# A change to a kernel

A Trainium2 kernel in raw Bass. Each change is traced through the code before it is run; then its result is given, and at the end why.

## The inputs

From the reference program:

~~~python
kernel_name = 'mk_gnn_preln_d2_gnn_r64_61bb0b'
~~~

The reference program's inputs, by name, type and shape:

~~~text
x: float32 [10000, 512]
src: int32 [15000]
dst: int32 [15000]
L0_gnn_W_l: float32 [3, 512, 512]
L0_gnn_W_r: float32 [3, 512, 512]
L0_gnn_b: float32 [3, 512]
L0_gnn_ln_g: float32 [3, 512]
L0_gnn_ln_b: float32 [3, 512]
L1_gnn_Ws_self: float32 [3, 512, 512]
L1_gnn_Ws_neigh: float32 [3, 512, 512]
L1_gnn_bs: float32 [3, 512]
~~~

## The kernel

This version passes the check below. Parts that the changes do not touch are left out, as marked.

~~~python
import concourse.bass as bass
from concourse import mybir
from contextlib import ExitStack
F32 = mybir.dt.float32
F32R = mybir.dt.float32r
BF16 = mybir.dt.bfloat16
I32 = mybir.dt.int32
ALU = mybir.AluOpType
ACT = mybir.ActivationFunctionType
AX = mybir.AxisListType
ds = bass.ds
P = 128
LN_EPS = 1e-5
def build_gnn(nc, x, src, dst, W_l, W_r, b0, ln_g, ln_b, Ws_self, Ws_neigh, b1, out):
    N, D = x.shape
    E = src.shape[0]
    KC = D // P
    LA, LB = W_l.shape[0], Ws_self.shape[0]
    L = LA + LB
    QUAD = 4
# ... lines 21 to 25 left out
    EC = E // EP
    CB = max(b for b in range(1, 7) if EC % (2 * b) == 0)
# ... lines 28 to 41 left out
    H = [nc.dram_tensor(f"h{l}", (rows_of[l] + 1, D), F32, kind="Internal").ap() for l in range(L)]
    x1_dram = nc.dram_tensor("x1", (NP, D), F32, kind="Internal").ap()
    ctx = ExitStack()
    with ctx:
        def sb(name, shape, dt):
            return ctx.enter_context(nc.sbuf_tensor(name, shape, dt))
        def sem(name):
            return ctx.enter_context(nc.semaphore(name))
        banks = [ctx.enter_context(nc.psum_tensor(f"bank{i}", [P, 512], F32)) for i in range(8)]
        N_CONSTS = 12
        A_COUNT = 2
        A_MID = A_COUNT + 2
        ROWS = 4
        GROUPS = NQ // ROWS
        assert NQ % ROWS == 0 and 2 * A_COUNT == ROWS and 2 * A_MID == 2 * ROWS
        STEPS = EC // (2 * A_COUNT * CB)
        assert EC == 2 * A_COUNT * CB * STEPS and NQ == 4 + 4 * (NQ // 2 - A_MID - 2)
# ... lines 59 to 70 left out
        zero_row = sb("zero_row", [1, D], F32)
        eps = sb("eps", [P, 1], F32)
        rank1 = sb("rank1", [P, K], F32)
        bias = sb("bias", [P, L, D], F32)
        gain = sb("gain", [P, LA, D], F32)
        shift = sb("shift", [P, LA, D], F32)
        bsum = sb("bsum", [P, LA], F32)
        G = sb("G", [P, QUAD, D], F32)
# ... lines 79 to 82 left out
        wspare, wspare_r = two_views("wspare", [P, 2, KC, D])
        wsum = sb("wsum", [P, 2 * KC], F32)
        wneg = sb("wneg", [P, 2 * KC], F32)
        OUT = sb("OUT", [P, QUAD, D], F32)
        wraw, wraw_r = two_views("wraw", [P, 2, KC, D])
        W, Wr = two_views("W", [P, 4, KC, D])
# ... lines 89 to 98 left out
        Y = sb("Y", [P, QUAD, D], F32)
# ... lines 100 to 106 left out
        work = sb("work", [P, 5, D], F32)
        HB, T1, T2, SQ = work[:, 0:2, :], work[:, 2, :], work[:, 3, :], work[:, 4, :]
# ... lines 109 to 130 left out
        edge_id = edges_b[:, :, 3].bitcast(I32)
        edge_dw = edges_b[:, :, 1:3]
        unit_i = sb("unit_i", [1, 2, NT], I32)
        stage_c = sb("stage_c", [P, LG, 2], I32)
        X = sb("X", [P, QUAD, KC, P], F32)
        XR = sb("XR", [P, QUAD, D], F32)
        xhi = sb("xhi", [P, 2, KC, P], F32R)
        xlo = sb("xlo", [P, 2, KC, P], F32R)
        vhi = sb("vhi", [P, KC, P], F32R)
        vlo = sb("vlo", [P, KC, P], F32R)
        stat = sb("stat", [P, 2, 4], F32)
        mvb = sb("mvb", [P, 2, QUAD, 6], F32)
        mv = sb("mv", [P, 2, QUAD, 2], F32)
        ms = sb("ms", [P, 2, 3, QUAD], F32)
        ystat = sb("ystat", [P, QUAD, 6], F32)
        flat_x = X[:, :, :, :].rearrange("p q c k -> p (q c k)")
        flat_xr = XR[:, :, :].rearrange("p q d -> p (q d)")
        flat_y = Y[:, :, :].rearrange("p q d -> p (q d)")
        ctab = flat_xr[:, 0:4 * EK].rearrange("p (c t) -> p c t", t=4)
        c_i = flat_xr[:, 4 * EK:8 * EK].bitcast(I32).rearrange("p (k c) -> p k c", k=4)
        c_f = flat_xr[:, 8 * EK:16 * EK].rearrange("p (k c) -> p k c", k=8)
        bk_eq = flat_x[:, 0:QUAD * EK].rearrange("p (b c) -> p b c", b=QUAD)
        bk_cum = flat_x[:, QUAD * EK:2 * QUAD * EK].rearrange("p (b c) -> p b c", b=QUAD)
        ones_row = flat_x[:, 2 * QUAD * EK:3 * QUAD * EK]
        bk_sum = flat_x[:, 3 * QUAD * EK:3 * QUAD * EK + EK]
        put_i = flat_x[:, 3 * QUAD * EK + EK:3 * QUAD * EK + 2 * EK].bitcast(I32)
        looked = flat_x[:, 3 * QUAD * EK + 2 * EK:3 * QUAD * EK + 2 * EK + 32 * LG] \
            .rearrange("p (c e t) -> p c e t", c=LG, e=2)
# ... lines 159 to 164 stand in the diff
        gstage = sb("gstage", [P, QUAD], I32)
        mstage = sb("mstage", [P, QUAD], I32)
        V = sb("V", [P, D], F32)
        wcen = [T1, T2, SQ, V[:, :]]
        XG = sb("XG", [P, 2, D], F32)
        XS = sb("XS", [P, 2, P], F32)
        stage_i = sb("stage_i", [P, QUAD], I32)
        xstage_i = sb("xstage_i", [P, 2], I32)
        xstage_f = sb("xstage_f", [P, 4], F32)
        astage = sb("astage", [P, 2 * QUAD], I32)
        pads_set = sem("pads_set")
        edges_loaded = sem("edges_loaded")
        consts_made = sem("consts_made")
        consts_cast = sem("consts_cast")
        dve_chain = sem("dve_chain")
        next_built = sem("next_built")
        next_stored = sem("next_stored")
        zero_rows = sem("zero_rows")
        cnt_built = sem("cnt_built")
        cnt_used = sem("cnt_used")
        cnt_done = sem("cnt_done")
        cnt_link = sem("cnt_link")
        nodes_counted = sem("nodes_counted")
        nodes_based = sem("nodes_based")
        tab_built = sem("tab_built")
        tab_stored = sem("tab_stored")
        perm_link = sem("perm_link")
        perm_built = sem("perm_built")
# ... lines 193 to 204 left out
        pm_staged = sem("pm_staged")
        pm_loaded = sem("pm_loaded")
        pm_done = sem("pm_done")
        free_chain = sem("free_chain")
        look_staged = sem("look_staged")
        look_loaded = sem("look_loaded")
        look_done = sem("look_done")
        buck_link = sem("buck_link")
        buck_counted = sem("buck_counted")
        buck_based = sem("buck_based")
        buck2_link = sem("buck2_link")
        edge_zeroed = sem("edge_zeroed")
        edge_placed = sem("edge_placed")
        put_staged = sem("put_staged")
        put_stored = sem("put_stored")
        edges_back = sem("edges_back")
        tables_ready = sem("tables_ready")
        vecs_loaded = sem("vecs_loaded")
        wraw_loaded = sem("wraw_loaded")
        w_summed = sem("w_summed")
        w_turned = sem("w_turned")
        w_copied = sem("w_copied")
        w_mean = sem("w_mean")
        w_centred = sem("w_centred")
        w_high = sem("w_high")
        w_low = sem("w_low")
        quads_ready = sem("quads_ready")
# ... lines 232 to 237 stand in the diff
        a_stored = [sem(f"a_stored{b}") for b in range(ROWS)]
        x_staged = sem("x_staged")
        y_staged = sem("y_staged")
        y_loaded = [sem(f"y_loaded{j}") for j in range(QUAD)]
        x1_ready = sem("x1_ready")
        x1_stored = [sem(f"x1_stored{j}") for j in range(QUAD)]
        y_mean = sem("y_mean")
        y_squared = sem("y_squared")
        y_rstd = sem("y_rstd")
        y_std = sem("y_std")
        y_norm = sem("y_norm")
        x0_loaded = [sem(f"x0_loaded{j}") for j in range(QUAD)]
        x_loaded = [sem(f"x_loaded{j}") for j in range(QUAD)]
        x1_loaded = [sem(f"x1_loaded{j}") for j in range(QUAD)]
        out_stored = [sem(f"out_stored{j}") for j in range(QUAD)]
        xt_ready = sem("xt_ready")
        xhi_ready = sem("xhi_ready")
        xlo_ready = sem("xlo_ready")
        xr_ready = sem("xr_ready")
        h_ready = sem("h_ready")
        hb_ready = sem("hb_ready")
        sq_ready = sem("sq_ready")
        std_ready = sem("std_ready")
        rstd_ready = sem("rstd_ready")
        h_scaled = sem("h_scaled")
        h_shifted = sem("h_shifted")
        out_ready = sem("out_ready")
# ... lines 265 to 295 left out
        def wait_alone(eng, name, value):
            eng.wait_ge(name, value)
            eng.sem_inc(waits_passed[eng.engine.name], 1)
# ... lines 299 to 318 left out
        def heavy_quads(eng, qh, others):
            with eng.Fori(0, others) as h:
                yield within(qh + h, 0, NQ - 2), h
            yield NQ - 1, others
        def is_last(q):
            return isinstance(q, int) and q == NQ - 1
# ... lines 325 to 361 left out
        def _(sp):
            def load_rows(b, row):
                sp.dma_start(rows_in_place[b], x[ds(row, QUAD * P), :].rearrange("(p c) d -> p c d", c=QUAD)).then_inc(a_loaded[b], 16)
            def store_rows(s, b, row):
                wait_alone(sp, a_out, QUAD * (s + 1))
                sp.dma_start(H[0][ds(row, QUAD * P), :].rearrange("(p c) d -> p c d", c=QUAD), rows_in_place[b]).then_inc(a_stored[b], 16)
# ... lines 368 to 371 left out
            for b in range(ROWS):
# ... lines 373 to 383 left out
            for l in range(LA):
                sp.dma_start(bias[:, l, :], b0[l, :].partition_broadcast(P)).then_inc(vecs_loaded, 16)
                sp.dma_start(gain[:, l, :], ln_g[l, :].partition_broadcast(P)).then_inc(vecs_loaded, 16)
                sp.dma_start(shift[:, l, :], ln_b[l, :].partition_broadcast(P)).then_inc(vecs_loaded, 16)
            for l in range(LB):
                sp.dma_start(bias[:, LA + l, :], b1[l, :].partition_broadcast(P)).then_inc(vecs_loaded, 16)
            sp.wait_ge(consts_made, N_CONSTS)
            for l in range(L):
                sp.dma_start(H[l][rows_of[l]:rows_of[l] + 1, :], zero_row[:, :]).then_inc(zero_rows, 16)
                if l:
                    sp.dma_start(H[l][TOP - P:TOP, :].rearrange("p (a d) -> p a d", a=2),
                                 zeros[:, 0:D // 2].unsqueeze(1).broadcast_to([P, 2, D // 2])).then_inc(zero_rows, 16)
            store_rows(0, 0, 0)
            def store_and_load(g):
                for b in range(ROWS):
                    s = ROWS * g + b + 1
                    store_rows(s, (b + 1) % ROWS, QUAD * P * s)
                    wait_alone(sp, a_stored[b], 16 * g + 16)
                    load_rows(b, QUAD * P * (s + ROWS - 1) if not isinstance(g, int) or b < ROWS - 1 else N - QUAD * P)
            with sp.Fori(0, GROUPS - 2) as g:
                store_and_load(g)
            store_and_load(GROUPS - 2)
            for s in range(NQ - ROWS + 1, NQ - 1):
                store_rows(s, s % ROWS, QUAD * P * s)
            sp.wait_ge(a_stored[(NQ - 2) % ROWS], 16 * GROUPS)
            store_rows(NQ - 1, ROWS - 1, N - QUAD * P)
            def load_tile(l, q, j):
# ... lines 411 to 415 left out
                if (l - 1 if isinstance(q, int) and q == 0 else l) < LA:
# ... lines 417 to 437 left out
            for l in range(L):
# ... lines 439 to 448 left out
                def quad(q, loads=False):
                    for j in range(QUAD):
# ... lines 451 to 457 left out
                        elif j < QUAD - 1:
                            store(l, q - 1 if isinstance(q, int) else within(q - 1, 0, NQ - 3), j + 1)
                        else:
                            store(l, q, 0)
                if l < L - 1:
                    with sp.Fori(1, NQ - 3) as q:
# ... lines 464 to 470 left out
                else:
                    with sp.Fori(1, NQ - 2) as q:
# ... lines 473 to 491 left out
        def _(pool):
            nc.gpsimd.memset(src_w[:, :], 0).then_inc(pads_set, 1)
            nc.gpsimd.memset(dst_w[:, :], FAR).then_inc(pads_set, 1)
            nc.gpsimd.iota(diff_i[:, :], [[1, P]], 0, -1).then_inc(consts_made, 1)
            nc.gpsimd.iota(iota_i[:, :], [[1, CH]], 0, 0).then_inc(consts_made, 1)
            nc.gpsimd.iota(nid_i[:, :], [[1, NT]], 0, NT).then_inc(consts_made, 1)
            nc.gpsimd.memset(ones[:, :], 1.0).then_inc(consts_made, 1)
            nc.gpsimd.memset(zeros[:, :], 0.0).then_inc(consts_made, 1)
            nc.gpsimd.memset(eps[:, :], LN_EPS).then_inc(consts_made, 1)
            nc.gpsimd.memset(zero_row[:, :], 0.0).then_inc(consts_made, 1)
            nc.gpsimd.memset(unit_i[:, :, :], 0).then_inc(consts_made, 1)
            nc.gpsimd.memset(stage_c[:, :, :], 0).then_inc(consts_made, 1)
            nc.gpsimd.memset(ntab[:, :, :], 0.0).then_inc(consts_made, 1)
            nc.gpsimd.memset(pos_node_i[:, :], 0).then_inc(consts_made, 1)
            nc.gpsimd.memset(pos_read_i[:, :], 0).then_inc(consts_made, 1)
            assert N_CONSTS == 12
# ... lines 508 to 535 left out
            with pool.If(general > 0):
                pool.wait_ge(tab_stored, 16)
                pool.wait_ge(edges_loaded, 64)
                for b in range(ROWS):
                    pool.wait_ge(a_stored[b], 16 * GROUPS)
# ... lines 541 to 543 left out
                with pool.Fori(0, EK // LG) as g:
# ... lines 545 to 558 left out
                with pool.Fori(0, EK // LG) as g:
# ... lines 560 to 607 left out
            def look(q, h):
# ... lines 609 to 617 left out
                with pool.If(q < qm):
                    rounds, past = (rounds0, 0) if isinstance(h, int) else rounds_of(pool, q)
                    with pool.Fori(0, rounds) as k:
# ... lines 621 to 657 left out
            def later_neighbours(l, q, slots, past, rounds):
                with pool.If(rounds > 1):
                    with pool.Fori(1, rounds) as k:
# ... lines 661 to 669 left out
            def begin_at_once(l):
# ... lines 671 to 673 left out
                with pool.If(rounds0 > 0):
                    for j in range(QUAD):
                        second_neighbour(l, qh, 0, j, 0)
                    with pool.If(rounds0 > 1):
                        with pool.Fori(1, rounds0) as k:
# ... lines 679 to 685 left out
            def light_quads(l):
# ... lines 687 to 711 left out
                with pool.If(plain_quads > 0):
                    with pool.Fori(0, plain_quads) as q:
                        plain(within(q, 0, NQ - 1))
                with pool.If(qh >= LEAD):
# ... lines 716 to 720 left out
                    else:
                        with pool.Fori(0, 2) as h:
# ... lines 723 to 727 left out
                    with pool.If(rounds0 > 1):
                        with pool.Fori(1, rounds0) as k:
# ... lines 730 to 734 left out
                    with pool.If(rounds0 < K - 1):
                        with pool.Fori(0, K - 1 - rounds0) as k:
# ... lines 737 to 743 left out
            def gather_units(l, q, h, j):
                if j % 2:
                    return
                with pool.If(general > 0):
# ... lines 748 to 750 left out
                    with pool.Fori(0, within(units + units_too, 1, 2 * (E // UNIT + 1))) as k:
# ... lines 752 to 758 left out
                        for c in range(2):
                            pool.indirect_dma_start(
                                out=XG[:, c, :], out_offset=None, in_=H[l],
# ... lines 762 to 793 left out
            def scatter_out(q, j, later):
                n = QUAD * q + j
                if not isinstance(q, int):
# ... lines 797 to 818 left out
            def heavy_steps(l):
# ... lines 820 to 822 left out
                with pool.Fori(0, nh) as h:
# ... lines 824 to 862 left out
            for b in range(ROWS):
                pool.wait_ge(a_stored[b], 16 * GROUPS)
            pool.wait_ge(pos_ready, 1)
            for l in range(L):
# ... lines 867 to 877 left out
                else:
                    begin_at_once(l)
                    begun(l)
                    if l == 1:
                        with pool.Fori(1, nh) as h:
# ... lines 883 to 893 left out
        def _(pe):
# ... lines 895 to 898 left out
            with pe.Fori(0, EC // (2 * CB)) as i:
# ... lines 900 to 912 left out
            def permute():
                perm = banks[1][:, 0:NT]
                mm(perm, zeros[:, 0:P], zeros[:, 0:NT], start=True, stop=False, skip_group_check=True)
                with pe.Fori(0, NQ // 2) as i:
# ... lines 917 to 966 left out
            def sum_edges(l, q, h, j):
                with pe.If(general > 0):
# ... lines 969 to 974 left out
                    with pe.Fori(0, units) as k:
# ... lines 976 to 978 left out
                        for c in range(2):
                            last = mm(psV[:, :], XS[:, c, :], XG[:, c, :], start=False, stop=False, skip_group_check=True)
# ... lines 981 to 983 left out
            def turn_v(l, q, h, j):
                pe.wait_ge(v_ready, QUAD * (l * nh + h) + j + 1 + V_CREDIT)
                for c in range(KC):
                    last = nc.tensor.transpose(psVT[:, c * P:(c + 1) * P], V[:, c * P:(c + 1) * P], ident[:, :])
# ... lines 988 to 1027 left out
            for l in range(L):
                pe.wait_ge(w_low, 8 * l + KC)
                with pe.If(qh > 0):
                    with pe.Fori(0, qh) as q:
# ... lines 1032 to 1043 left out
        def _(act):
            def split_weights():
                for m in range(2):
                    for c in range(KC):
                        act.wait_ge(w_turned, KC * m + c + 1)
                        if m:
                            act.wait_ge(w_low, c + 1)
                        nc.scalar.activation(wcen[c], banks[4 + c][:, :], ACT.Copy,
                                             accum_out=wsum[:, c:c + 1]).then_inc(w_copied, 1)
                    for c in range(KC):
                        act.wait_ge(w_centred, KC * m + c + 1)
                        nc.scalar.copy(w_part(0, 2 * m)[:, c, :], wcen[c]).then_inc(w_high, 1)
            def copy_next_weights(l, first):
                for k in (first, first + 1):
                    act.wait_ge(w_turned, 8 * l + k + 1)
                    nc.scalar.activation(w_full(l, 1 - k // KC)[:, k % KC, :], banks[6 + k % 2][:, :], ACT.Copy,
                                         accum_out=wsum[:, k:k + 1]).then_inc(w_copied, 1)
            def high_next_weights(l, m, chunks):
                for c in chunks:
                    full = w_full(l, m)[:, c, :]
                    high = w_part(l, 2 * m)[:, c, :]
                    if l < LA:
                        k = KC * (1 - m) + c
                        act.wait_ge(w_mean, 2 + 3 * (l - 1) + (1 if m else 2 + c // 2))
                        nc.scalar.activation(high, full, ACT.Identity, bias=wneg[:, k:k + 1]).then_inc(w_high, 1)
                    else:
                        act.wait_ge(w_summed, l + 1)
                        nc.scalar.copy(high, full).then_inc(w_high, 1)
            act.wait_ge(edges_loaded, 64)
            for k in range(K):
# ... lines 1074 to 1093 stand in the diff
            act.sem_inc(out_ready, OUT_CREDIT)
            act.sem_inc(xr_ready, XR_CREDIT)
            act.sem_inc(y_std, LAG)
            act.sem_inc(y_squared, LAG)
            for j in range(QUAD):
                act.sem_inc(out_stored[j], 16)
            def split(l, q, j):
                n = (l * NQ + q) * QUAD + j
                act.wait_ge(xt_ready, n + 1)
                b = parity(l, q, j)
                act.wait_ge(h_ready, (n if ends(q, j) else n + 1) + H_CREDIT - 2)
                nc.scalar.copy(xhi[:, b, :, :].rearrange("p c k -> p (c k)"), psT[b][:, :]).then_inc(xhi_ready, count(q, j))
                if l < LA:
                    if l < LA - 1:
                        act.wait_ge(out_ready, n + 1)
                    else:
                        act.wait_ge(out_ready, l * NT + j + 1)
                        act.wait_ge(x1_ready, QUAD * q + j + 1)
                    nc.scalar.copy(XR[:, j, :], X[:, j, :, :].rearrange("p c k -> p (c k)")).then_inc(xr_ready, count(q, j))
                    if l == 0 and not is_last(q):
                        nc.scalar.copy(gstage[:, j:j + 1], pos_read_i[:, ds(QUAD * q + QUAD + j, 1)]).then_inc(x_staged, 1)
            def own_part(l, q, h, j):
                hn = QUAD * (l * nh + h) + j
                if l == 0 and j == 0:
                    wait_alone(act, tabs_done, h + 1)
                act.wait_ge(*x_in(l, q, j))
                wait_alone(act, v_ready, (hn if ends(q, j) else hn + 1) + V_CREDIT - T_CREDIT)
                nc.scalar.activation(T[:, parity(l, q, j), :], X[:, j, :, :].rearrange("p c k -> p (c k)"), ACT.Copy,
                                     scale=own_t[:, ds(QUAD * q + j, 1)]).then_inc(t_ready, count(q, j))
            def normalise_x1(l, q, j):
                act.wait_ge(y_norm, QUAD * q + j + 1 + LAG)
                act.wait_ge(out_stored[j], 16 * ((LA - 1) * turns(j) + q) + 16)
                nc.scalar.activation(OUT[:, j, :], Y[:, j, :], ACT.Relu, bias=ystat[:, j, 5:6],
                                     scale=ystat[:, j, 4:5]).then_inc(out_ready, count(q, j))
            def x1_root(l, q, j):
                act.wait_ge(y_mean, QUAD * q + j + 1 + LAG)
                nc.scalar.activation(SQ, Y[:, j, :], ACT.Square, bias=ystat[:, j, 1:2],
                                     accum_out=ystat[:, j, 2:3]).then_inc(y_squared, count(q, j))
                act.wait_ge(y_squared, QUAD * q + j + 1 + LAG)
                nc.scalar.activation(ystat[:, j, 3:4], ystat[:, j, 2:3], ACT.Sqrt,
                                     bias=eps[:, 0:1], scale=1.0 / D).then_inc(y_std, count(q, j))
            def back(l, q, j):
# ... lines 1136 to 1138 left out
                if l < LA:
                    nc.scalar.activation(SQ, HB[:, b, :], ACT.Square,
                                         accum_out=stat[:, b, 0:1]).then_inc(sq_ready, count(q, j))
                    act.wait_ge(sq_ready, n + 1)
                    nc.scalar.activation(stat[:, b, 1:2], stat[:, b, 0:1], ACT.Sqrt,
                                         bias=eps[:, 0:1], scale=1.0 / D).then_inc(std_ready, count(q, j))
# ... lines 1145 to 1156 left out
            def tile(l, q, j, h=None):
                weights_next = h is not None and is_last(q) and l < L - 1
                turned_next = weights_next and l + 1 < LA
                coming = following(l, q, j)
                if h is None:
# ... lines 1162 to 1177 left out
                if h is not None and coming:
# ... lines 1179 to 1191 left out
            for l in range(L):
                with act.If(qh > 0):
                    with act.Fori(0, qh) as q:
# ... lines 1195 to 1208 left out
        def _(dve):
# ... lines 1210 to 1219 left out
            dve.wait_ge(consts_made, N_CONSTS)
            v.tensor_copy(nid[:, :], nid_i[:, :])
            v.tensor_copy(iota_b[:, :], iota_i[:, 0:P])
            v.tensor_copy(iota[:, :], iota_i[:, :])
            link(v.tensor_copy(diff[:, :], diff_i[:, :]))
            v.tensor_scalar(ident[:, :], diff[:, :], 0.0, None, ALU.is_equal)
            v.tensor_scalar(rank1[:, :], iota[:, 0:K], 1.0, None, ALU.add)
            v.tensor_scalar(real[:, :], nid[:, :], float(N), None, ALU.is_lt)
            v.tensor_scalar(below[:, :], diff[:, :], 0.0, None, ALU.is_gt).then_inc(consts_cast, 1)
            sf, df, af, bf, ns_e, self_e, e1, e2, snf, dnf = (e_f[:, k, :] for k in range(10))
            dve.wait_ge(edges_loaded, 64)
            v.tensor_copy(sf, src_w[:, 0:EC])
            link(v.tensor_copy(df, dst_w[:, 0:EC]))
            link(v.tensor_scalar(e1, df, 1.0 / NT, 0.5 / NT - 0.5, ALU.mult, ALU.add))
            link(v.tensor_copy(e_i[:, :], e1))
            v.tensor_tensor(self_b[:, :], sf, df, ALU.is_equal)
            link(v.tensor_copy(af, e_i[:, :]))
            v.tensor_tensor(self_e, sf, df, ALU.is_equal)
            link(v.scalar_tensor_tensor(bf, af, -float(NT), df, ALU.mult, ALU.add))
            link(v.tensor_scalar(e1, bf, float(NT), None, ALU.is_ge))
            link(v.scalar_tensor_tensor(e1, bf, 0.0, e1, ALU.is_lt, ALU.subtract))
            v.tensor_tensor(da_b[:, :], af, e1, ALU.subtract)
            link(v.scalar_tensor_tensor(db_b[:, :], e1, float(NT), bf, ALU.mult, ALU.add))
            def count_step(i, b):
                if not isinstance(i, int) or i > 1:
                    dve.wait_ge(cnt_used, i - 1)
                cols = ds(i * CB, CB)
                v.tensor_tensor(oh_b[:, b, :, 0, :], bc_out(iota_b[0:EP, 0:NT], CB), bc_in(db_b[:, cols], NT),
                                ALU.is_equal).then_inc(cnt_link, 1)
                v.tensor_tensor(oh_a[:, b, :, :], bc_out(iota_b[0:EP, :], CB), bc_in(da_b[:, cols], P), ALU.is_equal)
# ... lines 1250 to 1280 stand in the diff
            link(v.tensor_copy(dnf, dst_w[:, 1:EC + 1]))
            v.tensor_tensor(e2, dnf, df, ALU.is_lt)
            link(v.tensor_tensor(e1, snf, dnf, ALU.is_equal))
            link(v.tensor_tensor(e1, self_e, e1, ALU.is_gt))
            link(v.tensor_tensor(snf, dnf, df, ALU.is_equal))
            link(v.tensor_tensor(e1, e1, snf, ALU.mult))
            link(v.tensor_tensor(e1, e1, e2, ALU.max))
            v.tensor_reduce(nsm[0:EP, 21:22], e1, AX.X, ALU.add)
            for i in range(1, A_COUNT):
# ... lines 1290 to 1300 stand in the diff
            v.tensor_scalar(two, ns, 1.5, None, ALU.is_ge)
            v.tensor_scalar(three, ns, 2.5, None, ALU.is_ge)
            link(v.scalar_tensor_tensor(heavy, ns, 0.5, t1, ALU.is_gt, ALU.max))
            link(v.tensor_tensor(heavy, heavy, real[:, :], ALU.mult))
            v.tensor_reduce(nsm[:, 22:23], ns, AX.X, ALU.max)
            v.tensor_tensor_scan(hcum, ones[:, 0:NT], heavy, 0.0, ALU.mult, ALU.add)
            v.tensor_tensor_scan(bcum, ones[:, 0:NT], two, 0.0, ALU.mult, ALU.add)
# ... lines 1308 to 1316 stand in the diff
            link(v.tensor_copy(nsm[:, 0:10], banks[3][:, 0:10]))
            link(v.tensor_scalar(nsm[:, 10:11], nsm[:, 4:5], -1.0, float(TOP), ALU.mult, ALU.add))
            v.tensor_tensor(nsm[:, 18:19], nsm[:, 10:11], nsm[:, 5:6], ALU.add)
            v.tensor_tensor(nsm[:, 11:12], nsm[:, 6:7], nsm[:, 5:6], ALU.subtract)
            v.tensor_scalar(nsm[:, 12:13], nsm[:, 6:7], -1.0, None, ALU.mult)
            v.tensor_tensor(nsm[:, 19:20], nsm[:, 10:11], nsm[:, 6:7], ALU.add)
            v.tensor_tensor(nsm[:, 13:14], nsm[:, 8:9], nsm[:, 9:10], ALU.add)
            v.scalar_tensor_tensor(hcum, hcum, nsm[:, 0:1], heavy, ALU.add, ALU.subtract)
            v.scalar_tensor_tensor(bcum, bcum, nsm[:, 1:2], two, ALU.add, ALU.subtract)
            link(v.scalar_tensor_tensor(ccum, ccum, nsm[:, 2:3], three, ALU.add, ALU.subtract))
            v.tensor_scalar(nsm[:, 14:15], nsm[:, 13:14], 0.5, None, ALU.is_lt)
            link(v.scalar_tensor_tensor(first, fcum, nsm[:, 3:4], cntf, ALU.add, ALU.subtract))
            v.tensor_scalar(first_i[:, :], first, float(E - 1), None, ALU.min).then_inc(first_ready, 1)
            v.scalar_tensor_tensor(t1, nid[:, :], float(TOP), hcum, ALU.is_lt, ALU.mult)
            link(v.scalar_tensor_tensor(t0, hcum, 2.0, bcum, ALU.mult, ALU.subtract))
            link(v.scalar_tensor_tensor(t0, t0, nsm[:, 18:19], nid[:, :], ALU.add, ALU.subtract))
            link(v.tensor_tensor(pos, nid[:, :], t1, ALU.subtract))
            link(v.tensor_tensor(t0, t0, heavy, ALU.mult))
            v.scalar_tensor_tensor(t1, bcum, 2.0, ccum, ALU.mult, ALU.subtract)
            link(v.tensor_tensor(pos, pos, t0, ALU.add))
            link(v.scalar_tensor_tensor(t1, t1, nsm[:, 11:12], hcum, ALU.add, ALU.subtract))
            link(v.tensor_tensor(t1, t1, two, ALU.mult))
            v.scalar_tensor_tensor(t0, ccum, 2.0, bcum, ALU.mult, ALU.subtract)
            link(v.tensor_tensor(pos, pos, t1, ALU.add))
            link(v.scalar_tensor_tensor(t0, t0, nsm[:, 12:13], three, ALU.add, ALU.mult))
            link(v.tensor_tensor(pos, pos, t0, ALU.add))
            v.tensor_scalar(t1, pos, float(TOP), -2.0 * P, ALU.is_ge, ALU.mult)
# ... lines 1344 to 1356 stand in the diff
            v.tensor_copy(ntab[:, :, 1], inv)
# ... lines 1358 to 1364 stand in the diff
                link(v.tensor_scalar(out, small_i[0:1, 1:2], float(most), None, ALU.min))
            top, lead, n_lead, more, multi, any_m, q_m, n_m, t_two, t_three, again, n_two, n_three = (
# ... lines 1367 to 1373 stand in the diff
            link(v.tensor_scalar(n_lead, lead, -1.0, float(NQ), ALU.mult, ALU.add))
            v.tensor_copy(scal_i[0:1, 0:1], lead)
            v.tensor_copy(scal_i[0:1, 5:6], n_lead)
            v.tensor_scalar(scal_i[0:1, 8:9], lead, -1.0, float(NQ - 1), ALU.mult, ALU.add)
            link(v.tensor_scalar(more, top, -1.0, 0.0, ALU.add, ALU.max))
            link(v.tensor_tensor(more, more, regular, ALU.mult))
            v.tensor_scalar(any_m, more, 0.5, None, ALU.is_gt)
            quad_of(multi, n_two, 9, NQ)
            link(v.tensor_tensor(q_m, multi, any_m, ALU.mult))
            v.tensor_copy(scal_i[0:1, 2:3], q_m)
            quad_of(t_three, n_three, 9, NQ)
            link(v.tensor_scalar(again, more, -1.0, 0.0, ALU.add, ALU.max))
            v.tensor_scalar(rt[0:1, 0, :], iota[0:1, 0:NQ], q_m, None, ALU.is_lt)
            link(v.tensor_scalar(rt[0:1, 1, :], iota[0:1, 0:NQ], t_three, again, ALU.is_lt, ALU.mult))
            link(v.tensor_tensor(rt[0:1, 2, :], rt[0:1, 0, :], rt[0:1, 1, :], ALU.add))
            link(v.scalar_tensor_tensor(rt[0:1, 2, :], iota[0:1, 0:NQ], lead, rt[0:1, 2, :], ALU.is_ge, ALU.mult))
            link(v.tensor_tensor_scan(rt[0:1, 3, :], ones[0:1, 0:NQ], rt[0:1, 2, :], 0.0, ALU.mult, ALU.add))
            v.memset(rnd_i[0:1, :, NQ:NQ + 1], 0)
            v.tensor_tensor(rnd_i[0:1, 1, 0:NQ], rt[0:1, 3, :], rt[0:1, 2, :], ALU.subtract)
            v.tensor_copy(scal_i[0:1, 3:4], rt[0:1, 3, NQ - 1:NQ])
            link(v.scalar_tensor_tensor(rt[0:1, 4, :], iota[0:1, 0:NQ], lead, rt[0:1, 2, :], ALU.is_equal, ALU.mult))
            v.tensor_reduce(scal_f[0:1, 13:14], rt[0:1, 4, :], AX.X, ALU.add)
            link(v.tensor_tensor(rt[0:1, 5, :], rt[0:1, 2, :], rt[0:1, 4, :], ALU.subtract))
            v.tensor_scalar(prev_i[0:1, :], iota[0:1, 0:NQ], -1.0, 0.0, ALU.add, ALU.max)
            v.tensor_copy(rnd_i[0:1, 0, 0:NQ], rt[0:1, 5, :])
            v.tensor_copy(scal_i[0:1, 6:7], scal_f[0:1, 13:14])
            link(v.tensor_scalar(n_m, lead, float(LEAD) - 0.5, float(-LEAD), ALU.is_gt, ALU.mult))
# ... lines 1401 to 1404 left out
            def weights():
                dve.wait_ge(wraw_loaded, 32 * KC)
                v.tensor_tensor(wraw[:, 1, :, :].rearrange("p c n -> p (c n)"),
                                wraw[:, 1, :, :].rearrange("p c n -> p (c n)"),
                                wraw[:, 0, :, :].rearrange("p c n -> p (c n)"), ALU.add).then_inc(w_summed, 1)
                for m in range(2):
                    i = KC * m
                    dve.wait_ge(w_copied, i + KC)
                    v.tensor_scalar(wneg[:, 0:KC], wsum[:, 0:KC], -1.0 / D, None, ALU.mult).then_inc(w_mean, 1)
                    dve.wait_ge(w_mean, m + 1)
                    for c in range(KC):
                        v.tensor_scalar(wcen[c], wcen[c], wneg[:, c:c + 1], None,
                                        ALU.add).then_inc(w_centred, 1)
                    for c in range(KC):
                        dve.wait_ge(w_high, i + c + 1)
                        v.tensor_tensor(w_part(0, 2 * m + 1)[:, c, :], wcen[c], w_part(0, 2 * m)[:, c, :].bitcast(F32),
                                        ALU.subtract).then_inc(w_low, 1)
            weights()
            def perm_step(i, b):
                if not isinstance(i, int) or i > 1:
                    dve.wait_ge(perm_used, i - 1)
                cols = ds(i * QUAD, QUAD)
                oh = perm_oh[:, b, :, :]
                v.tensor_tensor(oh[:, :, P:], bc_out(iota[:, 0:NT], QUAD), bc_in(qt_f[:, 0, cols], NT),
                                ALU.is_equal).then_inc(perm_link, 1)
                v.tensor_tensor(oh[:, :, 0:P], bc_out(iota[:, 0:P], QUAD), bc_in(qt_f[:, 1, cols], P), ALU.is_equal)
                dve.wait_ge(perm_link, i + 1)
# ... lines 1432 to 1446 stand in the diff
            v.tensor_copy(pos_node_i[:, 0:NT], banks[1][:, 0:NT])
            link(v.tensor_copy(pos_f[:, :], banks[1][:, 0:NT]))
            v.tensor_scalar(pos_read_i[:, 0:NT], pos_f[:, :], float(N - 1), None, ALU.min).then_inc(pos_ready, 1)
            dve.wait_ge(vecs_loaded, 16 * (3 * LA + LB))
            link(v.tensor_reduce(bsum[:, :], bias[:, 0:LA, :], AX.X, ALU.add))
            link(v.tensor_scalar(bsum[:, :], bsum[:, :], -1.0 / D, None, ALU.mult))
            for l in range(LA):
                link(v.tensor_scalar(bias[:, l, :], bias[:, l, :], bsum[:, l:l + 1], None, ALU.add))
            general = is_general(dve)
            qh, nh = first_heavy(dve)
            others = other_heavy(dve)
            qm, rounds_all = first_multi(dve)
            freed = [0]
            def link2(ins):
                freed[0] += 1
                ins.then_inc(free_chain, 1)
                dve.wait_ge(free_chain, freed[0])
            with dve.If(general > 0):
                c_bk, c_lo, c_pl, c_ph, c_pos, c_ok, c_put, _c = (c_f[:, k, :] for k in range(8))
                for b in range(ROWS):
                    dve.wait_ge(a_stored[b], 16 * GROUPS)
                v.memset(cnt_pb[:, :], 0.0)
                v.memset(ones_row[:, :], 1.0)
                link2(v.memset(c_ok, 0.0))
                link2(v.tensor_copy(c_ok[0:EP, :], ns_e))
                dve.wait_ge(look_done, EK // LG)
                link2(v.tensor_copy(c_i[:, 0, :], ctab[:, :, 2]))
# ... lines 1474 to 1485 left out
                with dve.Fori(0, nh) as k:
# ... lines 1487 to 1534 left out
                with dve.Fori(0, nh) as k:
# ... lines 1536 to 1568 left out
            def reciprocal_std(l, q, j):
                dve.wait_ge(std_ready, (l * NQ + q) * QUAD + j + 1)
                b = parity(l, q, j)
                v.reciprocal(stat[:, b, 2:3], stat[:, b, 1:2]).then_inc(rstd_ready, count(q, j))
            def scale(l, q, j):
# ... lines 1574 to 1580 left out
            def residual(l, q, j):
# ... lines 1582 to 1587 left out
                else:
# ... lines 1589 to 1591 left out
                    v.scalar_tensor_tensor(Y[:, j, :], T2, 0.0, XR[:, j, :], ALU.max, ALU.add,
                                           accum_out=ystat[:, j, 0:1]).then_inc(x1_ready, count(q, j))
            def x1_mean(l, q, j):
                dve.wait_ge(x1_ready, QUAD * q + j + 1 + LAG)
                v.tensor_scalar(ystat[:, j, 1:2], ystat[:, j, 0:1], -1.0 / D, None, ALU.mult).then_inc(y_mean, count(q, j))
            def x1_reciprocal_std(l, q, j):
                dve.wait_ge(y_std, QUAD * q + j + 1 + LAG)
                v.reciprocal(ystat[:, j, 4:5], ystat[:, j, 3:4]).then_inc(y_rstd, count(q, j))
# ... lines 1600 to 1602 left out
            def add_bias(l, q, j):
# ... lines 1604 to 1608 left out
                v.tensor_tensor(HB[:, b, :], psH[b][:, :], bias[:, l, :], ALU.add).then_inc(hb_ready, count(q, j))
# ... lines 1610 to 1627 left out
            def mean_next_weights(l, first, count):
                dve.wait_ge(w_copied, 8 * l + first + count)
                v.tensor_scalar(wneg[:, first:first + count], wsum[:, first:first + count], -1.0 / D, None,
# ... lines 1631 to 1641 left out
            def complete(l, q, h, j):
# ... lines 1643 to 1656 left out
                v.scalar_tensor_tensor(V[:, :], G[:, j, :], share, T[:, b, :], ALU.mult, ALU.add).then_inc(v_ready, count(q, j))
# ... lines 1658 to 1688 left out
            def tile(l, q, j, h=None):
                bias_first = [(1, add_bias)] if l < L - 1 else []
                weights_next = h is not None and is_last(q) and l < L - 1
                if h is None:
                    lagged(l, q, j, *bias_first, *([(2, scale)] if l < LA else []))
# ... lines 1694 to 1696 left out
                else:
# ... lines 1698 to 1707 left out
                    if l < LA:
                        lagged(l, q, j, (2, scale), (2, shift_up))
# ... lines 1710 to 1721 left out
            def last_tiles(l):
                q, j = NQ - 1, QUAD - 1
                two_back, back = slots(q)[-3:-1]
                if l < LA - 1:
                    scale(l, q, back)
# ... lines 1727 to 1730 left out
                if l < LA - 1:
                    reciprocal_std(l, q, j)
                    scale(l, q, j)
                    shift_up(l, q, j)
                    residual(l, q, j)
                if l == LA - 1:
                    for k, k_back in ((back, two_back), (j, back)):
                        scale(l, q, k)
# ... lines 1739 to 1750 left out
            for l in range(L):
                with dve.If(qh > 0):
                    with dve.Fori(0, qh) as q:
# ... lines 1754 to 1780 left out
~~~

## The check

Each version is built for the chip and then run in the instruction-level simulator with its race detector on. The run must end, and the outputs must be finite and agree with the reference within bounds. A version can fail by a data race, a semaphore race, a deadlock, NaN or inf, wrong values, a read of memory that it has not written, or a refusal by the build. The simulator fills memory that was never written with NaN and refuses most reads of bytes that still belong to an earlier tile.

## Change 1, to the kernel above

~~~diff
--- before.py
+++ after.py
@@ -159,6 +159,7 @@
         put_r = flat_y[:, 0:4 * EK].rearrange("p (c t) -> p c t", t=4)
         ub = flat_y[:, 4 * EK:4 * EK + 7 * NT].rearrange("p (k c) -> p k c", k=7)
         cnt_pb = flat_y[:, 4 * EK + 7 * NT:4 * EK + 8 * NT]
+        sums = sb("sums", [P, 2, 2, QUAD], F32)
         rows_in_place = [X[:, :, :, :].rearrange("p q c k -> p q (c k)"), XR[:, :, :], G[:, :, :], OUT[:, :, :]]
         T = sb("T", [P, 2, D], F32)
         next_w = T[0:EP, :, :].rearrange("p a d -> p (a d)")[:, 0:EC * K].rearrange("p (c k) -> p c k", k=K)
@@ -232,6 +233,8 @@
         a_loaded = [sem(f"a_loaded{b}") for b in range(ROWS)]
         a_stats = sem("a_stats")
         a_link = sem("a_link")
+        a_link2 = sem("a_link2")
+        a_summed = sem("a_summed")
         a_std = sem("a_std")
         a_norm = sem("a_norm")
         a_out = sem("a_out")
@@ -1074,20 +1077,36 @@
                 last = nc.scalar.copy(next_w[:, :, k], src_w[:, k:k + EC])
             last.then_inc(next_built, 1)
             def normalise(g, b):
-                s, two = ROWS * g + b, b % 2
-                act.wait_ge(a_stats, s + 1)
-                nc.scalar.activation(ms[:, two, 0, :], mv[:, two, :, 1], ACT.Sqrt, bias=eps[:, 0:1]).then_inc(a_std, 1)
+                s, two = ROWS * (g if isinstance(g, int) else g + 2) + b, b % 2
+                if not isinstance(g, int):
+                    act.wait_ge(a_stats, ROWS * g + b + 1)
+                    nc.scalar.activation(ms[:, two, 0, :], mv[:, two, :, 1], ACT.Sqrt,
+                                         bias=eps[:, 0:1]).then_inc(a_std, 1)
                 act.wait_ge(a_norm, s + 1)
                 for j in range(QUAD):
                     nc.scalar.activation(rows_in_place[b][:, j, :], rows_in_place[b][:, j, :], ACT.Relu,
                                          bias=ms[:, two, 2, j:j + 1], scale=ms[:, two, 1, j:j + 1]).then_inc(a_out, 1)
-            for g in range(2):
+            spare = [work[:, k, :] for k in range(5)] + [V[:, :], XG[:, 0, :], XG[:, 1, :]]
+            def sum_rows(g, b):
+                s, two = ROWS * g + b, b % 2
+                act.wait_ge(a_loaded[b], 16 * g + 16)
+                for k, (func, scale, bias) in enumerate(((ACT.Copy, -1.0 / D, None), (ACT.Square, 1.0, 0))):
+                    for j in range(QUAD):
+                        shifted = {} if bias is None else {"bias": sums[:, two, bias, j:j + 1]}
+                        nc.scalar.activation(spare[QUAD * k + j], rows_in_place[b][:, j, :], func, scale=scale,
+                                             accum_out=sums[:, two, k, j:j + 1], **shifted).then_inc(a_summed, 1)
+                    act.wait_ge(a_summed, QUAD * (2 * s + k + 1))
+                nc.scalar.activation(ms[:, two, 0, :], sums[:, two, 1, :], ACT.Sqrt, bias=eps[:, 0:1],
+                                     scale=1.0 / D).then_inc(a_std, 1)
+            sum_rows(0, 0)
+            for s in range(2 * ROWS):
+                if s + 1 < 2 * ROWS:
+                    sum_rows((s + 1) // ROWS, (s + 1) % ROWS)
+                normalise(s // ROWS, s % ROWS)
+            split_weights()
+            with act.Fori(0, GROUPS - 2) as k:
                 for b in range(ROWS):
-                    normalise(g, b)
-            split_weights()
-            with act.Fori(2, GROUPS) as g:
-                for b in range(ROWS):
-                    normalise(g, b)
+                    normalise(k, b)
             act.wait_ge(quads_ready, 1)
             qh, nh = first_heavy(act)
             others = other_heavy(act)
@@ -1250,31 +1269,37 @@
                 dve.wait_ge(cnt_link, i + 1)
                 v.tensor_tensor(oh_b[:, b, :, 1, :], oh_b[:, b, :, 0, :], bc_in(self_b[:, cols], NT),
                                 ALU.mult).then_inc(cnt_built, 1)
-            def moments(g, b):
-                s, two = ROWS * g + b, b % 2
-                if not isinstance(g, int) or s > 1:
-                    dve.wait_ge(a_out, QUAD * (s - 1))
-                dve.wait_ge(a_loaded[b], 16 * g + 16)
+            def moments(k, b):
+                s, two = ROWS * (k + 2) + b, b % 2
+                dve.wait_ge(a_out, QUAD * (s - 1))
+                dve.wait_ge(a_loaded[b], 16 * (k + 2) + 16)
                 for j in range(QUAD):
                     v.bn_stats(mvb[:, two, j, :], rows_in_place[b][:, j, :]).then_inc(a_link, 1)
-                wait_alone(dve, a_link, (QUAD + 1) * s + QUAD)
+                wait_alone(dve, a_link, (QUAD + 1) * (ROWS * k + b) + QUAD)
                 for j in range(QUAD):
                     last = v.bn_aggr(mv[:, two, j, :], mvb[:, two, j, :])
                 last.then_inc(a_stats, 1)
-            def scales(g, b):
-                s, two = ROWS * g + b, b % 2
+            def scales(k, b):
+                s, two = ROWS * (k + 2) + b, b % 2
                 dve.wait_ge(a_std, s + 1)
                 v.reciprocal(ms[:, two, 1, :], ms[:, two, 0, :]).then_inc(a_link, 1)
-                dve.wait_ge(a_link, (QUAD + 1) * s + QUAD + 1)
+                dve.wait_ge(a_link, (QUAD + 1) * (ROWS * k + b) + QUAD + 1)
                 v.scalar_tensor_tensor(ms[:, two, 2, :], mv[:, two, :, 0], -1.0, ms[:, two, 1, :], ALU.mult,
                                        ALU.mult).then_inc(a_norm, 1)
+            def first_scales(s):
+                two = s % 2
+                dve.wait_ge(a_std, s + 1)
+                if s > 1:
+                    dve.wait_ge(a_out, QUAD * (s - 1))
+                v.reciprocal(ms[:, two, 1, :], ms[:, two, 0, :]).then_inc(a_link2, 1)
+                dve.wait_ge(a_link2, s + 1)
+                v.tensor_tensor(ms[:, two, 2, :], sums[:, two, 0, :], ms[:, two, 1, :], ALU.mult).then_inc(a_norm, 1)
             def counts(i):
                 for b in (2 * i, 2 * i + 1):
-                    moments(0, b)
                     for k in range(STEPS * b, STEPS * (b + 1)):
                         count_step(k, k % 2)
-                        if k % STEPS == 0:
-                            scales(0, b)
+                        if k % STEPS == STEPS // 2:
+                            first_scales(b)
             counts(0)
             v.tensor_copy(snf, src_w[:, 1:EC + 1])
             v.tensor_tensor(ns_e, sf, df, ALU.not_equal)
@@ -1290,11 +1315,10 @@
                 counts(i)
             hcum, bcum, ccum, fcum, cntf, loops, ns, inv, heavy, two, three, own, t0, pos, t1, first = (
                 nd[:, k, :] for k in range(16))
-            moments(1, 0)
             dve.wait_ge(cnt_done, 1)
             v.tensor_copy(loops, banks[2][:, NT:2 * NT])
             link(v.tensor_copy(cntf, banks[2][:, 0:NT]))
-            scales(1, 0)
+            first_scales(4)
             v.tensor_tensor(ns, cntf, loops, ALU.subtract)
             v.tensor_scalar(t0, cntf, 1.0, None, ALU.max)
             link(v.tensor_scalar(t1, cntf, 0.5, None, ALU.is_lt))
@@ -1308,9 +1332,8 @@
             link(v.tensor_tensor_scan(ccum, ones[:, 0:NT], three, 0.0, ALU.mult, ALU.add))
             v.tensor_scalar(nsm[:, 20:21], nsm[:, 22:23], K + 0.5, None, ALU.is_gt)
             v.tensor_tensor_scan(fcum, ones[:, 0:NT], cntf, 0.0, ALU.mult, ALU.add).then_inc(nodes_counted, 1)
-            moments(1, 1)
             link(v.reciprocal(inv, t0))
-            scales(1, 1)
+            first_scales(5)
             link(v.tensor_tensor(t0, loops, inv, ALU.mult))
             link(v.scalar_tensor_tensor(own, t0, -1.0, heavy, ALU.add, ALU.mult))
             dve.wait_ge(nodes_based, 1)
@@ -1344,13 +1367,12 @@
             link(v.tensor_scalar(t0, pos, float(TOP - P), float(P), ALU.is_ge, ALU.mult))
             link(v.tensor_tensor(t0, t0, t1, ALU.add))
             link(v.tensor_tensor(pos, pos, t0, ALU.add))
-            moments(1, 2)
             link(v.tensor_copy(qt_i[:, 0, :], pos))
             v.tensor_scalar(qt_i[:, 1, :], qt_i[:, 0, :], 7, None, ALU.arith_shift_right)
             link(v.tensor_scalar(qt_i[:, 2, :], qt_i[:, 0, :], P - 1, None, ALU.bitwise_and))
             v.tensor_copy(qt_f[:, 0, :], qt_i[:, 1, :])
             link(v.tensor_copy(qt_f[:, 1, :], qt_i[:, 2, :]))
-            scales(1, 2)
+            first_scales(6)
             link(v.tensor_scalar(t1, ns, nsm[:, 14:15], None, ALU.mult))
             v.tensor_tensor(nvalid[:, :, :], bc_out(rank1[:, :], NT), bc_in(t1, K), ALU.is_le)
             v.tensor_copy(ntab[:, :, 0], pos)
@@ -1358,7 +1380,6 @@
             v.tensor_copy(ntab[:, :, 2], own)
             link(v.scalar_tensor_tensor(t0, pos, -float(NP), real[:, :], ALU.add, ALU.mult))
             v.tensor_scalar(ntab[:, :, 5].bitcast(I32), t0, float(NP), None, ALU.add).then_inc(tab_built, 1)
-            moments(1, 3)
             def quad_of(out, value, shift, most):
                 link(v.tensor_copy(small_i[0:1, 0:1], value))
                 link(v.tensor_scalar(small_i[0:1, 1:2], small_i[0:1, 0:1], shift, None, ALU.arith_shift_right))
@@ -1367,7 +1388,7 @@
                 scal_f[0:1, k:k + 1] for k in range(13))
             regular = nsm[0:1, 14:15]
             link(v.tensor_reduce(top, banks[3][0:1, P:2 * P], AX.X, ALU.max))
-            scales(1, 3)
+            first_scales(7)
             v.tensor_scalar(n_two, nsm[0:1, 18:19], float(QUAD * P - 1), None, ALU.add)
             v.tensor_scalar(n_three, nsm[0:1, 19:20], float(QUAD * P - 1), None, ALU.add)
             quad_of(lead, nsm[0:1, 10:11], 9, NQ - 2)
@@ -1432,15 +1453,15 @@
                 v.tensor_tensor(oh[:, :, P:], oh[:, :, P:], bc_in(nid[:, cols], NT), ALU.mult).then_inc(perm_built, 1)
             for b in range(2):
                 perm_step(b, b)
-            with dve.Fori(2, GROUPS - 1) as g:
+            with dve.Fori(0, GROUPS - 3) as k:
                 for b in range(ROWS):
-                    moments(g, b)
-                    perm_step(2 * ROWS * (g - 2) + 2 + 2 * b, 0)
-                    scales(g, b)
-                    perm_step(2 * ROWS * (g - 2) + 3 + 2 * b, 1)
+                    moments(k, b)
+                    perm_step(2 * ROWS * k + 2 + 2 * b, 0)
+                    scales(k, b)
+                    perm_step(2 * ROWS * k + 3 + 2 * b, 1)
             for b in range(ROWS):
-                moments(GROUPS - 1, b)
-                scales(GROUPS - 1, b)
+                moments(GROUPS - 3, b)
+                scales(GROUPS - 3, b)
             for b in range(2):
                 perm_step(NQ - 2 + b, b)
             dve.wait_ge(perm_done, 1)
~~~

### Trace

1. The diff in order.
 - It adds SBUF tensor `sums` [P,2,2,QUAD] F32 (64 bytes per partition).
 - It adds semaphores `a_link2` and `a_summed`.
 - ACT: `normalise` runs its own Sqrt only for a loop variable. New `sum_rows` runs Copy and Square with accumulators into `sums`, dumps elementwise results into `spare` (work 0..4, V, XG 0..1), and writes `ms[:, two, 0, :]` by Sqrt with `eps`. A software-pipelined loop covers s = 0..7, then `Fori(0, GROUPS - 2)`.
 - DVE: `moments` and `scales` are rebased to k = g-2. New `first_scales` uses `a_link2`. `counts` and the straight-line code drop eight moments and call `first_scales` 0..7. The final loop is `Fori(0, GROUPS - 3)`, plus a tail at GROUPS-3.

2. Space and operands. 64 bytes is small growth. ACT accepts [P,1] scale and bias operands and gives an accumulator output, as the Trainium skill's ScalarE page states. Square with a bias and Sqrt with `scale=1.0 / D` already occur in `x1_root`. The loop names `scale` and `bias` are local to `sum_rows`, so the outer `bias` tensor is untouched.

3. Arithmetic. Copy with scale -1/D accumulates -mean in sums[two,0,j]. Square with that bias accumulates the sum of (x-mean)^2. Sqrt(sum/D + eps) is the std. `first_scales` takes the reciprocal, then -mean*rstd. These match `bn_aggr` and the old -mean*rstd formula.

4. `a_summed`. For s=0, Copy makes 4 increments and the wait is 4*(0+0+1)=4. Square makes it 8, wait 8. For s=1 the waits are 12 and 16; for s=7, 60 and 64. One engine increments and waits. The Square's bias and the Sqrt's input are thus complete before being read, and each rewrite of a `spare` slot follows a finished write.

5. Counts at the hand-over. `a_std` and `a_norm` gain 8 from the first phase. For k=0, b=0, s=8, `scales` waits `a_std` 9 and `normalise` waits `a_norm` 9. `a_stats` waits ROWS*0+0+1=1, and its first increment is now from `moments(0,0)`. `a_link`: 4 bn_stats meet wait 4, the reciprocal meets wait 5; at b=1 the waits are 9 and 10. Last: ACT k=GROUPS-3 gives s=4*GROUPS-4..4*GROUPS-1, and the DVE tail at GROUPS-3 gives the same steps. `perm_step` starts at 2 as before, since g-2=k. All agree.

6. Can the new pipeline lock? ACT runs sum0, sum1, norm0, sum2, norm1 and so on. `first_scales(s)` needs a_std s+1 and a_out 4(s-1), that is sum(s) and norm(s-2), both before norm(s) in ACT's stream. The load for step 4 follows `store_rows(1, ...)`, which needs a_out 8 (norm1), while sum4 stands after norm2. The load for step 7 needs norm4, while sum7 stands after norm5. No cycle appears. `counts` fires once per b even with STEPS=1, because 1//2=0.

7. Are the parity slots safe? sum2 rewrites ms[0,0] and sums[0] after norm0. Norm0 waited for a_norm 1, which DVE posts after reading both. `first_scales(2)` rewrites ms[0,1] after a_out 4, so norm0's reads are done. `moments(0,0)` waits a_out 28 and a_loaded[0] 48; that load follows the stores of steps 0 and 4. These hold.

8. The `spare` targets. V and XG are separate tensors whose printed uses are late. work[2..4] and V were already ACT scratch in `split_weights`, but at a later point. Whether left-out lines 109 to 130 place a view on `work` cannot be read from the page. `split_weights` rewrites work 2..4 and V after sum7's waits, which closes the ACT side.

9. Removed waits and what they carried. Formerly the first Sqrt on ACT followed `act.wait_ge(a_stats, s + 1)`. The DVE instruction that posted `a_stats` came after `dve.wait_ge(consts_made, N_CONSTS)`. That chain ordered Pool's `nc.gpsimd.memset(eps[:, :], LN_EPS).then_inc(consts_made, 1)` before ACT's `bias=eps[:, 0:1]`. Does anything replace it for `sum_rows(0, 0)`?

10. ACT's stream from its start is `act.wait_ge(edges_loaded, 64)`, the `next_w` copies, then sum_rows(0,0): `act.wait_ge(a_loaded[b], 16 * g + 16)` with value 16, eight activations with own `a_summed` waits, then Sqrt reading `eps`. No `consts_made` wait and no DVE semaphore stands before that Sqrt. All lines between are printed; the rest is function definitions.

11. Could `a_loaded[0]` or `edges_loaded` carry the order? The load descends from a DMA of external `x` issued by SP. SP's printed `sp.wait_ge(consts_made, N_CONSTS)` comes later, just before the zero rows and `store_rows(0, 0, 0)`. The edge loads fill `src_w` and `dst_w`, whose pads signal a separate semaphore, `pads_set`, incremented by Pool's first two memsets. The `eps` memset is eighth in Pool's list, so that semaphore cannot cover it. The lines issuing the edge loads are left out; DVE waits `consts_made` and `edges_loaded` separately, which fits the two being independent.

12. sum_rows(1,0) on buffer 1 also runs before norm0, with only another load wait, so its Sqrt is equally unordered. From norm0 on, a_norm brings in DVE's `consts_made` wait and later Sqrts are covered. Two reads of `eps` therefore race with Pool's write. The engines are independent streams tied only by semaphores, per the Trainium skill's architecture overview. In time the memset probably lands first, so NaN is unlikely, yet nothing orders the pair.

13. Weighing. Counters, slots and formula hold. The aliasing of `work` stays unseen. The unordered `eps` read in the first two Sqrts is present on every schedule and would be met first, at the start of ACT's work. The forecast is a data race on `eps` between Pool's memset and ACT's Sqrt.

Verdict before the run: it fails with a data race (chance of passing: 12 in 100).

### Result

The version failed with a data race.

~~~text
RaceCondition: Single-core race (core 0)
READ(eps) without proper synchronization with prior op WRITE(eps) which is Pool instruction #13, but this READ is only synchronized with Pool instructions through #6.
Prior Instruction I-1559 :  PL Memset out=[dt.float32@eps_set:[[1, 128], [1, 1]]] mode=Const constant=925353388  update:S[consts_made]++1
Current Instruction I-15856 : ACT Activation wait:S[a_summed]>=8 out=[dt.float32@ms_set:[[24, 128], [1, 4]]] in=[dt.float32@sums_set+4:[[16, 128], [1, 4]], dt.float32@eps_set:[[1, 128], [1, 1]], 0.001953125, 0] func=ActivationFunctionType.Sqrt  update:S[a_std]++1
~~~

## Trying a fix

Steps 9 to 12 found it: `READ(eps)` is ACT's Sqrt after `S[a_summed]>=8`, and Pool instruction #13 is the memset raising `consts_made`. One ACT wait for `N_CONSTS` before `sum_rows(0, 0)` covers this Sqrt and the one in `sum_rows(1, 0)`.

~~~diff
--- before.py
+++ after.py
@@ -1099,4 +1099,5 @@
                 nc.scalar.activation(ms[:, two, 0, :], sums[:, two, 1, :], ACT.Sqrt, bias=eps[:, 0:1],
                                      scale=1.0 / D).then_inc(a_std, 1)
+            act.wait_ge(consts_made, N_CONSTS)
             sum_rows(0, 0)
             for s in range(2 * ROWS):
~~~

The printed Pool stream increments `consts_made` twelve times, so a wait for 12 counts the `eps` memset and every other increment. Those instructions need nothing from ACT, so the wait should not lock. No new count or space is added. The remaining risk is a fault hidden behind the first: a left-out view on `work` could be in use while `spare` is written. The printed counts and parity slots hold, so a pass is more likely. Chance of passing: 83 in 100.

The patched version passed the check.

The pass confirms that the wait orders the `eps` memset before ACT's reads and brings no lock; the patched version was not run on a chip. It cures the fault. It gives up the sums' freedom to start before the constants are made; a wait just before the first Sqrt would keep that for the eight sums of step 0. The text before the patch names "the one in `sum_rows(1, 0)`" beside the reported Sqrt; that call is step 4, already covered by `a_norm`. The second Sqrt that needed the wait is in `sum_rows(0, 1)`.

## Why change 1 failed

The Trainium skill's architecture overview gives the rule: engines run in parallel, tied only by semaphores, and unsynchronised access to one memory is a real hazard. Before the change, ACT's wait on `a_stats` protected the read through DVE's own wait for the constants. A chip is exposed too: a Sqrt that outran the memset would use stale bytes as eps. How often that would happen was not run.

The trace in hindsight. The forecast was right, and by the real cause; steps 9 to 11 decided it. Recounted: `a_summed` waits of 4, 8, 12, 16, 60 and 64; `a_link` 4, 5, 9, 10; `a_out` 28 and `a_loaded[0]` 48; `eps` eighth in Pool's printed list. One name in step 12 is false: the second call, on buffer 1, is `sum_rows(0, 1)`, since the arguments are `(g, b)`. `sum_rows(1, 0)` is step 4 on buffer 0; it stands after norm2, so `a_norm` already covers its Sqrt. The count of two racing reads holds.

Step 8 left the aliasing of `work` open, and step 11 rested in part on unseen edge-load lines. The message settles step 11's doubt: neither load wait ordered the memset before ACT's read. The patched version passes in the simulator with `spare`, the counters and the pipeline unchanged, so step 8's doubt raised no objection there.

To carry over. When a change drops a wait on another engine's semaphore, list what that wait ordered indirectly, constants such as `eps` included. Then look for a path that still orders each of those accesses before the later ones that depend on it, on every engine that makes them.
